# A change to a kernel

A Trainium2 kernel in Tile for eight cores. Each change is traced through the code before it is run; then its result is given, and at the end why.

## The inputs

From the reference program:

~~~python
kernel_name = 'mk_seq_postln_d1_jaxref_r8_49c361'
_drawn_inputs = setup_float32
def setup_float32(seed: int=0):
    np.random.seed(seed)
    _w = jnp.asarray
    def _L0_attn_setup():
        import jax, jax.numpy as jnp
        import numpy as np
        N_HEAD = 16
        N_EMBED = 256
        N_BLOCK = 256
        THETA = 10000.0
        def _rope_cos_sin(n_head, head_dim):
            freqs = THETA ** (-(jnp.arange(0, head_dim, 2, dtype=jnp.float32) / head_dim))
            t = jnp.arange(n_head, dtype=jnp.float32)
            ang = jnp.outer(t, freqs)
            return (jnp.cos(ang)[None, :, None, :], jnp.sin(ang)[None, :, None, :])
        def _apply_rope(x, cos, sin):
            B, H, T, hd = x.shape
            xp = x.reshape(B, H, T, hd // 2, 2)
            a, b = (xp[..., 0], xp[..., 1])
            out = jnp.stack([a * cos - b * sin, a * sin + b * cos], axis=-1)
            return out.reshape(B, H, T, hd)
        key = jax.random.key(0)
        ks = jax.random.split(key, 5)
        E = N_EMBED
        x = jax.random.normal(ks[0], (2, 256, E), dtype=jnp.float32)
        s = 1.0 / np.sqrt(E)
        w_attn = jax.random.normal(ks[1], (E, 3 * E), dtype=jnp.float32) * s
        b_attn = jnp.zeros((3 * E,), dtype=jnp.float32)
        w_proj = jax.random.normal(ks[2], (E, E), dtype=jnp.float32) * s
        b_proj = jnp.zeros((E,), dtype=jnp.float32)
        return {'x': x, 'w_attn': w_attn, 'b_attn': b_attn, 'w_proj': w_proj, 'b_proj': b_proj}
    _L0_attn_in = _L0_attn_setup()
    def _L0_ffn_setup():
        import jax, jax.numpy as jnp
        import numpy as np
        D_MODEL = 256
        FFN = 512
        N_EXPERTS = 8
        TOP_K = 2
        key = jax.random.key(0)
        k1, k2, k3, k4 = jax.random.split(key, 4)
        scale = 0.02
        hidden_states = jax.random.normal(k1, (4, 128, D_MODEL), dtype=jnp.float32)
        router_w = jax.random.normal(k2, (N_EXPERTS, D_MODEL), dtype=jnp.float32) * scale
        ws = jax.random.normal(k3, (N_EXPERTS, 2 * FFN, D_MODEL), dtype=jnp.float32) * scale
        w2s = jax.random.normal(k4, (N_EXPERTS, D_MODEL, FFN), dtype=jnp.float32) * scale
        return {'hidden_states': hidden_states, 'router_w': router_w, 'ws': ws, 'w2s': w2s}
    _L0_ffn_in = _L0_ffn_setup()
    _d = {'L0_attn_x': _L0_attn_in['x'], 'L0_attn_w_attn': _L0_attn_in['w_attn'], 'L0_attn_b_attn': _L0_attn_in['b_attn'], 'L0_attn_w_proj': _L0_attn_in['w_proj'], 'L0_attn_b_proj': _L0_attn_in['b_proj'], 'L0_ffn_router_w': _L0_ffn_in['router_w'], 'L0_ffn_ws': _L0_ffn_in['ws'], 'L0_ffn_w2s': _L0_ffn_in['w2s']}
    _x0 = _d['L0_attn_x']
    _d['L0_attn_x'] = jax.random.normal(jax.random.fold_in(jax.random.key(0), 1), (4, 512, 256), dtype=_x0.dtype)
    del _x0
    return _d
def setup_float32(seed=0):
    import zlib
    import numpy as np
    out = dict(_drawn_inputs(seed))
    spreads = {'L0_attn_b_attn': (0.0, 0.751), 'L0_attn_b_proj': (0.0, 0.1)}
    factors = {'L0_ffn_router_w': 3.812, 'L0_ffn_ws': 3.319, 'L0_ffn_w2s': 3.322}
    for name, (base, spread) in spreads.items():
        noise = np.random.default_rng([zlib.crc32(name.encode()), seed]).standard_normal(out[name].shape)
        drawn = base * np.exp(spread * noise) if base else spread * noise
        out[name] = jnp.asarray(drawn.astype(out[name].dtype))
    for name, factor in factors.items():
        out[name] = (out[name] * factor).astype(out[name].dtype)
    return out
def setup_inputs():
    return {k: jnp.asarray(v).astype(jnp.bfloat16) for k, v in setup_float32(0).items()}
~~~

## The kernel

This version passes the check below.

~~~python
from contextlib import ExitStack
import concourse.bass as bass
from concourse import mybir
BF = mybir.dt.bfloat16
FH = mybir.dt.float16
F32 = mybir.dt.float32
U32 = mybir.dt.uint32
I32 = mybir.dt.int32
ALU = mybir.AluOpType
AX = mybir.AxisListType
ACTF = mybir.ActivationFunctionType
NEG = -1.0e30
EPS = 1e-5
LIM2 = 75.0 * 75.0
H, HD, E, D, T, CAP = 16, 16, 8, 256, 512, 64
def input_shard_spec():
    return {"L0_attn_x": (("core_a", "core_b"), None, None)}
def layernorm(nc, work, dst, src, mhalf):
    stats = work.tile([128, 6], F32, name="stats", tag="stats")
    mv = work.tile([128, 2], F32, name="mv", tag="mv")
    rs = work.tile([128, 1], F32, name="rs", tag="rs")
    nc.vector.bn_stats(stats[:], src)
    nc.vector.bn_aggr(mv[:], stats[:])
    nc.vector.tensor_scalar(rs[:], mv[:, 1:2], EPS, None, op0=ALU.add)
    nc.gpsimd.tensor_tensor(rs[:], rs[:], mhalf[:], op=ALU.pow)
    nc.vector.tensor_scalar(dst, src, mv[:, 0:1], rs[:], op0=ALU.subtract, op1=ALU.mult)
    return rs
class Banks:
    def __init__(self, pool, banks):
        self.pool, self.banks, self.n = pool, banks, 0
    def tile(self, shape, dtype, name, tag=None):
        bank = self.banks[self.n % len(self.banks)]
        self.n += 1
        return self.pool.tile(shape, dtype, name=f"{name}_b{bank}_{self.n}", offset=2048 * bank)
def safe_path(nc, ins, pools, g, res):
    const, work, psS, psM, psO = pools
    x, w_attn, b_attn = ins["L0_attn_x"], ins["L0_attn_w_attn"], ins["L0_attn_b_attn"]
    id_b, ones, brow, wp, rw_sb = g["id_b"], g["ones"], g["brow"], g["wp"], g["rw_sb"]
    wsT, w2T, mhalf, wa = g["wsT"], g["w2T"], g["mhalf"], g["wa"]
    x_sb = const.tile([128, 4, D], BF, name="x_sb")
    h_sp = g["h_sp"]
    for pos, blk in enumerate((h_sp, 1 - h_sp, 3 - h_sp, 2 + h_sp)):
        nc.sync.dma_start(out=x_sb[:, pos, :], in_=x[0, bass.ds(blk * 128, 128), :])
    id_f = const.tile([128, 128], F32, name="id_f")
    nc.gpsimd.tensor_copy(id_f[:], id_b[:])
    rwT = const.tile([128, 2, E], F32, name="rwT_s")
    p = psM.tile([128, 2, E], BF, name="pm", tag="pm")
    for k in range(2):
        nc.tensor.transpose(p[:, k, :], rw_sb[:, k * 128:(k + 1) * 128], id_b[0:E, 0:E])
    nc.vector.tensor_copy(rwT[:], p[:])
    wq_aug = const.tile([128, H, 32], BF, name="wq_aug")
    wk_aug = const.tile([128, H, 32], BF, name="wk_aug")
    nc.vector.memset(wq_aug[:], 0.0)
    nc.vector.memset(wk_aug[:], 0.0)
    ba = b_attn[:].rearrange("(o t h d) -> o t h d", o=1, t=3, h=H)
    nc.sync.dma_start(out=wq_aug[0:1, :, 0:HD], in_=ba[:, 0])
    nc.sync.dma_start(out=wk_aug[0:1, :, 0:HD], in_=ba[:, 1])
    dmask = const.tile([128, 128], BF, name="dmask_s")
    nc.gpsimd.memset(dmask[:], 0.0)
    nc.gpsimd.affine_select(out=dmask[:], in_=dmask[:], pattern=[[-1, 128]], base=0,
                            channel_multiplier=1, compare_op=ALU.is_ge, fill=NEG)
    iota8 = const.tile([128, E], F32, name="iota8")
    nc.gpsimd.iota(iota8[:], pattern=[[1, E]], base=0, channel_multiplier=0,
                   allow_small_or_imprecise_dtypes=True)
    nc.vector.memset(wk_aug[0:1, :, 16:17], 1.0)
    nc.vector.memset(wk_aug[32:33, :, 17:18], 1.0)
    nc.vector.memset(wk_aug[64:65, :, 18:19], 1.0)
    nc.vector.memset(wq_aug[32:33, :, 17:18], 1.0)
    nc.vector.memset(wq_aug[64:65, :, 18:19], 1.0)
    aug_k = const.tile([128, T], BF, name="aug_k")
    aug_q = const.tile([128, 2, 128], BF, name="aug_q")
    nc.vector.memset(aug_k[:], 0.0)
    nc.vector.memset(aug_q[:], 0.0)
    nc.vector.memset(aug_k[0:1, :], 1.0)
    nc.vector.memset(aug_q[0:1, :, :], 1.0)
    nc.vector.memset(aug_q[32:33, 0, :], 1.0)
    nc.vector.memset(aug_q[64:65, 1, :], 1.0)
    flag = const.tile([128, 2, 128], BF, name="flag")
    nc.vector.memset(flag[:], 0.0)
    nc.vector.memset(flag[32:33, 0, :], NEG)
    nc.vector.memset(flag[64:65, 1, :], NEG)
    h_v = g["h_v"]
    flag2 = flag[:].rearrange("p a b -> p (a b)")
    nc.vector.tensor_copy(aug_k[32:33, 128:256], flag2[32:33, bass.ds(h_v * 128, 128)])
    nc.vector.tensor_copy(aug_k[64:65, 384:512], flag2[64:65, bass.ds(h_v * 128, 128)])
    wq = const.tile([128, 2, H, 32], BF, name="wq")
    wk = const.tile([128, 2, H, 32], BF, name="wk")
    nc.vector.memset(wq[:], 0.0)
    nc.vector.memset(wk[:], 0.0)
    for k in range(2):
        nc.vector.tensor_copy(wq[:, k, :, 0:HD], wa[:, k, 0:D].rearrange("p (h d) -> p h d", h=H))
        nc.vector.tensor_copy(wk[:, k, :, 0:HD], wa[:, k, D:2 * D].rearrange("p (h d) -> p h d", h=H))
    xT = const.tile([128, 2, T], BF, name="xT_s")
    for pos in range(4):
        p = psM.tile([128, 2, 128], BF, name="pm", tag="pm")
        for k in range(2):
            nc.tensor.transpose(p[:, k, :], x_sb[:, pos, k * 128:(k + 1) * 128], id_b[:])
        nc.vector.tensor_copy(xT[:, :, pos * 128:(pos + 1) * 128], p[:])
    kT = const.tile([128, 4, T], BF, name="kT_s")
    qT = const.tile([128, 4, 2, 128], BF, name="qT_s")
    xq = xT[:].rearrange("p k (s two t) -> p k s two t", s=2, two=2)
    for c in range(4):
        p = psM.tile([128, T], F32, name="pm", tag="pm")
        for k in range(2):
            nc.tensor.matmul(p[:], wk[:, k, 4 * c:4 * c + 4, :], xT[:, k, :], start=k == 0, stop=False)
        nc.tensor.matmul(p[:], wk_aug[:, 4 * c:4 * c + 4, :], aug_k[:], start=False, stop=True)
        nc.vector.tensor_copy(kT[:, c, :], p[:])
        p = psM.tile([128, 2, 128], F32, name="pm", tag="pm")
        for k in range(2):
            nc.tensor.matmul(p[:], wq[:, k, 4 * c:4 * c + 4, :], xq[:, k, :, 0, :], start=k == 0, stop=False)
        nc.tensor.matmul(p[:], wq_aug[:, 4 * c:4 * c + 4, :], aug_q[:], start=False, stop=True)
        nc.vector.tensor_copy(qT[:, c], p[:])
    v = const.tile([128, 4, H, 17], BF, name="v_s")
    nc.vector.memset(v[:], 16.0)
    for pos in range(4):
        p = psM.tile([128, H, HD], F32, name="pm", tag="pm")
        for k in range(2):
            nc.tensor.matmul(p[:], xT[:, k, pos * 128:(pos + 1) * 128], wa[:, k, 2 * D:3 * D],
                             start=k == 0, stop=False)
        nc.tensor.matmul(p[:], ones[:], brow[:, 2 * D:3 * D], start=False, stop=True)
        nc.vector.tensor_copy(v[:, pos, :, 0:HD], p[:])
    def attention(s):
        n = 2 * (s + 1)
        diag = 2 * s
        negm = work.tile([128, H, 32], BF, name="negm", tag="negm")
        nc.vector.memset(negm[:], 0.0)
        qa = work.tile([128, 4, 128], BF, name="qa", tag="qa")
        o = psO.tile([128, H, 17], F32, name="po", tag="po")
        for c in range(4):
            for half in range(2):
                p = psS.tile([128, 2, 512], F32, name="ps", tag="ps")
                for jj in range(2):
                    r = slice(32 * (2 * half + jj), 32 * (2 * half + jj) + 32)
                    nc.tensor.matmul(p[:, jj, 0:n * 128], qT[r, c, s, :], kT[r, c, 0:n * 128],
                                     start=True, stop=True)
                for jj in range(2):
                    nc.tensor.matmul(p[:, jj, diag * 128:(diag + 1) * 128], id_b[:], dmask[:],
                                     start=False, stop=True, skip_group_check=True)
                hh = 4 * c + 2 * half
                nc.vector.tensor_reduce(negm[:, hh:hh + 2, 16:17], p[:, :, 0:n * 128], axis=AX.X,
                                        op=ALU.max, negate=True)
            p = psM.tile([128, 128], BF, name="pm", tag="pm")
            nc.tensor.transpose(p[:], negm[:, 4 * c:4 * c + 4, :], id_b[:])
            nc.vector.tensor_tensor(qa[:, c, :], p[:], qT[:, c, s, :], op=ALU.add)
        for c in range(4):
            for half in range(2):
                p = psS.tile([128, 2, 512], F32, name="ps", tag="ps")
                for b in range(n):
                    for jj in range(2):
                        r = slice(32 * (2 * half + jj), 32 * (2 * half + jj) + 32)
                        nc.tensor.matmul(p[:, jj, b * 128:(b + 1) * 128], kT[r, c, b * 128:(b + 1) * 128],
                                         qa[r, c, :], start=True, stop=True)
                hh = 4 * c + 2 * half
                pT = work.tile([128, 2, 4, 128], BF, name="pT_s", tag="pT_s")
                nc.scalar.activation(pT[:, :, 0:n, :].rearrange("p h b q -> p h (b q)"), p[:, :, 0:n * 128], ACTF.Exp)
                nc.gpsimd.affine_select(out=pT[:, :, diag, :], in_=pT[:, :, diag, :],
                                        pattern=[[0, 2], [1, 128]], base=0, channel_multiplier=-1,
                                        compare_op=ALU.is_ge, fill=0.0)
                for jj in range(2):
                    for b in range(n):
                        nc.tensor.matmul(o[:, hh + jj, :], pT[:, jj, b, :], v[:, b, hh + jj, :],
                                         start=b == 0, stop=b == n - 1)
        rec = work.tile([128, H, 1], F32, name="rec_s", tag="rec_s")
        nc.vector.reciprocal(rec[:], o[:, :, 16:17])
        on = work.tile([128, H, HD], BF, name="on_s", tag="on_s")
        nc.vector.tensor_tensor(on[:], o[:, :, 0:HD], rec[:].to_broadcast([128, H, HD]), op=ALU.mult)
        oT = work.tile([128, 2, 128], BF, name="oT_s", tag="oT_s")
        p = psM.tile([128, 2, 128], BF, name="pm", tag="pm")
        for k in range(2):
            nc.tensor.transpose(p[:, k, :], on[:, 8 * k:8 * k + 8, :], id_b[:])
        nc.vector.tensor_copy(oT[:], p[:])
        y = psM.tile([128, D], F32, name="pm", tag="pm")
        nc.tensor.matmul(y[:], id_b[:], x_sb[:, 2 * s, :], start=True, stop=False)
        nc.tensor.matmul(y[:], ones[:], brow[:, 3 * D:4 * D], start=False, stop=False)
        for k in range(2):
            nc.tensor.matmul(y[:], oT[:, k, :], wp[:, k, :], start=False, stop=k == 1)
        return y
    x2 = const.tile([128, 2, D], F32, name="x2_s")
    x2T = const.tile([128, 2, 2, 128], BF, name="x2T_s")
    comb = const.tile([128, 2, E], F32, name="comb_s")
    acc = const.tile([128, 2, D], F32, name="acc_s")
    def post(s, y):
        layernorm(nc, work, x2[:, s, :], y[:], mhalf)
        p = psM.tile([128, 2, 128], F32, name="pm", tag="pm")
        for k in range(2):
            nc.tensor.transpose(p[:, k, :], x2[:, s, k * 128:(k + 1) * 128], id_f[:])
        x2f = work.tile([128, 2, 128], F32, name="x2f_s", tag="x2f_s")
        nc.vector.tensor_copy(x2T[:, :, s, :], p[:])
        nc.vector.tensor_copy(x2f[:], p[:])
        lg = psM.tile([128, E], F32, name="pm", tag="pm")
        for k in range(2):
            nc.tensor.matmul(lg[:], x2f[:, k, :], rwT[:, k, :], start=k == 0, stop=k == 1)
        ls = work.tile([128, E], F32, name="ls_s", tag="ls_s")
        nc.vector.tensor_copy(ls[:], lg[:])
        top = work.tile([128, 8], F32, name="top_s", tag="top_s")
        idx = work.tile([128, 8], U32, name="idx_s", tag="idx_s")
        idf = work.tile([128, 2], F32, name="idf_s", tag="idf_s")
        nc.vector.max_with_indices(top[:], idx[:], ls[:])
        nc.vector.tensor_copy(idf[:], idx[:, 0:2])
        dl = work.tile([128, 1], F32, name="dl_s", tag="dl_s")
        w = work.tile([128, 2], F32, name="w_s", tag="w_s")
        nc.vector.tensor_tensor(dl[:], top[:, 0:1], top[:, 1:2], op=ALU.subtract)
        nc.scalar.activation(dl[:], dl[:], ACTF.Tanh, scale=0.5)
        nc.vector.tensor_scalar(w[:, 0:1], dl[:], 0.5, 0.5, op0=ALU.mult, op1=ALU.add)
        nc.vector.tensor_scalar(w[:, 1:2], dl[:], -0.5, 0.5, op0=ALU.mult, op1=ALU.add)
        c2 = work.tile([128, E], F32, name="c2_s", tag="c2_s")
        nc.vector.tensor_scalar(comb[:, s, :], iota8[:], idf[:, 0:1], w[:, 0:1], op0=ALU.is_equal, op1=ALU.mult)
        nc.vector.tensor_scalar(c2[:], iota8[:], idf[:, 1:2], w[:, 1:2], op0=ALU.is_equal, op1=ALU.mult)
        nc.vector.tensor_tensor(comb[:, s, :], comb[:, s, :], c2[:], op=ALU.add)
    def moe(e, s):
        p = psS.tile([128, 2, 4, 128], F32, name="ps", tag="ps")
        for gu in range(2):
            for i in range(4):
                for k in range(2):
                    nc.tensor.matmul(p[:, gu, i, :], wsT(e, k, 4 * gu + i),
                                     x2T[:, k, s, :], start=k == 0, stop=k == 1)
        sg = work.tile([128, 4, 128], BF, name="sg_s", tag="sg_s")
        nc.scalar.activation(sg[:], p[:, 0], ACTF.Silu)
        hT = work.tile([128, 4, 128], BF, name="hT_s", tag="hT_s")
        nc.vector.tensor_tensor(hT[:], p[:, 1], sg[:], op=ALU.mult)
        y = psO.tile([128, D], F32, name="po", tag="po")
        for i in range(4):
            nc.tensor.matmul(y[:], hT[:, i, :], w2T(e, i), start=i == 0, stop=i == 3)
        prev = x2[:, s, :] if e == 0 else acc[:, s, :]
        nc.vector.scalar_tensor_tensor(acc[:, s, :], y[:], comb[:, s, e:e + 1], prev, op0=ALU.mult, op1=ALU.add)
    for s in range(2):
        post(s, attention(s))
    for s in range(2):
        for e in range(E):
            moe(e, s)
    for s in range(2):
        layernorm(nc, work, res[:, s, :], acc[:, s, :], mhalf)
def kernel(tc, ins, outs):
    nc = tc.nc
    x = ins["L0_attn_x"]
    w_attn, b_attn = ins["L0_attn_w_attn"], ins["L0_attn_b_attn"]
    w_proj, b_proj = ins["L0_attn_w_proj"], ins["L0_attn_b_proj"]
    rw, ws, w2s = ins["L0_ffn_router_w"], ins["L0_ffn_ws"], ins["L0_ffn_w2s"]
    out = outs[0]
    with ExitStack() as st:
        const = st.enter_context(tc.sbuf_pool(name="const", bufs=1))
        work = st.enter_context(tc.sbuf_pool(name="work", bufs=2))
        big = st.enter_context(tc.sbuf_pool(name="big", bufs=4))
        psum = st.enter_context(tc.psum_pool(name="psum", bufs=1))
        st.enter_context(tc.manual_schedule())
        def bank(b, shape, dtype, name):
            return psum.tile(shape, dtype, name=name, offset=2048 * b)
        x_nat = const.tile([128, 4, D], BF, name="x_nat")
        nc.sync.dma_start(out=x_nat[:], in_=x[0].rearrange("(n p) d -> p n d", p=128))
        wa = const.tile([128, 2, 3 * D], BF, name="wa")
        wav = w_attn[:, :].rearrange("(k p) f -> p k f", p=128)
        nc.scalar.dma_start(out=wa[:, :, 0:2 * D], in_=wav[:, :, 0:2 * D])
        brow = const.tile([128, 4 * D], BF, name="brow")
        rw_sb = const.tile([E, D], BF, name="rw_sb")
        nc.sync.dma_start(out=rw_sb[:], in_=rw[:, :])
        wp = const.tile([128, 2, D], BF, name="wp")
        nc.sync.dma_start(out=wp[:], in_=w_proj[:, :].rearrange("(k p) f -> p k f", p=128))
        nc.gpsimd.memset(brow[:], 0.0)
        nc.scalar.dma_start(out=wa[:, :, 2 * D:3 * D], in_=wav[:, :, 2 * D:3 * D])
        nc.sync.dma_start(out=brow[0:1, 0:3 * D], in_=b_attn[:].rearrange("(o f) -> o f", o=1))
        nc.sync.dma_start(out=brow[0:1, 3 * D:4 * D], in_=b_proj[:].rearrange("(o f) -> o f", o=1))
        bv = const.tile([128, 1, D], BF, name="bv")
        bp = const.tile([128, 1, D], BF, name="bp")
        nc.scalar.dma_start(out=bv[:, 0], in_=b_attn[2 * D:3 * D].partition_broadcast(128))
        nc.scalar.dma_start(out=bp[:, 0], in_=b_proj[:].partition_broadcast(128))
        wsT_t = [const.tile([128, 2, 2048], BF, name=f"wsT{q}") for q in range(4)]
        w2T_t = [const.tile([128, 4, 512], BF, name=f"w2T{q}") for q in range(4)]
        for q in range(4):
            nc.sync.dma_start_transpose(out=wsT_t[q][:], in_=ws[2 * q:2 * q + 2].rearrange("e f d -> (e f) d"))
            nc.sync.dma_start_transpose(out=w2T_t[q][:], in_=w2s[2 * q:2 * q + 2].rearrange("e d f -> (e d) f"))
        def wsT(e, k, i):
            return wsT_t[e // 2][:, k, (e % 2) * 1024 + i * 128:(e % 2) * 1024 + (i + 1) * 128]
        def w2T(e, i):
            return w2T_t[e // 2][:, i, (e % 2) * D:(e % 2 + 1) * D]
        warm = const.tile([128, 512], BF, name="warm")
        nc.vector.memset(warm[:], 0.0)
        id_b = const.tile([128, 128], BF, name="id_b")
        nc.vector.memset(id_b[:], 1.0)
        ind = const.tile([128, 8, 16], BF, name="ind")
        nc.vector.memset(ind[:], 1.0)
        ind2 = ind[:].rearrange("p a b -> p (a b)")
        mhalf = const.tile([128, 1], F32, name="mhalf")
        nc.vector.memset(mhalf[:], -0.5)
        h_v = nc.vector.snap(nc.vector.partition_id() % 2)
        ones = const.tile([128, 128], BF, name="ones")
        nc.vector.memset(ones[:], 1.0)
        tri = const.tile([128, 128], BF, name="tri")
        nc.vector.memset(tri[:], 1.0)
        v = const.tile([128, 5, H, 17], FH, name="v")
        nc.vector.memset(v[:, 0:4, :, 16:17], 16.0)
        nc.vector.memset(v[:, 4], 0.0)
        lim = const.tile([1, 11], F32, name="lim")
        nc.vector.memset(lim[:, 0:8], float(CAP) + 0.5)
        nc.vector.memset(lim[:, 8:10], -127.5)
        nc.vector.memset(lim[:, 10:11], 256.5)
        tiny = const.tile([128, 1], F32, name="tiny")
        nc.scalar.activation(tiny[:], mhalf[:], ACTF.Exp)
        nc.gpsimd.affine_select(out=id_b[:], in_=id_b[:], pattern=[[-1, 128]], base=0,
                                channel_multiplier=1, compare_op=ALU.is_equal, fill=0.0)
        par_i = const.tile([128, 1], I32, name="par_i")
        nc.gpsimd.iota(par_i[:], pattern=[[0, 1]], base=0, channel_multiplier=1)
        nc.gpsimd.affine_select(out=ind[:], in_=ind[:], pattern=[[-16, 8], [0, 16]], base=0,
                                channel_multiplier=1, compare_op=ALU.is_ge, fill=0.0)
        nc.gpsimd.affine_select(out=ind[:], in_=ind[:], pattern=[[16, 8], [0, 16]], base=15,
                                channel_multiplier=-1, compare_op=ALU.is_ge, fill=0.0)
        id_h = const.tile([128, 128], FH, name="id_h")
        nc.gpsimd.tensor_copy(id_h[:], id_b[:])
        nc.gpsimd.affine_select(out=tri[:], in_=tri[:], pattern=[[1, 128]], base=-1,
                                channel_multiplier=-1, compare_op=ALU.is_ge, fill=0.0)
        iom = const.tile([128, CAP], BF, name="iom")
        nc.gpsimd.iota(iom[:], pattern=[[1, CAP]], base=-128, channel_multiplier=0,
                       allow_small_or_imprecise_dtypes=True)
        wpx = const.tile([128, 2, D + E], FH, name="wpx")
        nc.gpsimd.tensor_copy(wpx[:, :, 0:D], wp[:])
        h_p = nc.tensor.snap(nc.tensor.partition_id() % 2)
        d0 = bank(0, [128, 512], F32, "d0")
        for i in range(7):
            nc.tensor.matmul(d0[:], warm[:, 0:128], warm[:], start=True, stop=True)
        meo = const.tile([128, 2], F32, name="meo")
        nc.vector.tensor_scalar(par_i[:], par_i[:], 16, None, op0=ALU.bitwise_and)
        nc.vector.tensor_scalar(meo[:, 0:1], par_i[:], 8, None, op0=ALU.is_lt)
        nc.vector.tensor_scalar(meo[:, 1:2], par_i[:], 8, None, op0=ALU.is_gt)
        xT = const.tile([128, 2, T], BF, name="xT")
        px = [bank(6 + i, [128, 2, 2, 128], BF, f"px{i}") for i in range(2)]
        for n in range(4):
            for k in range(2):
                nc.tensor.transpose(px[n // 2][:, n % 2, k, :], x_nat[:, n, k * 128:(k + 1) * 128], id_b[:])
        for pos, blk in enumerate((h_v, 1 - h_v, 1 - h_v, h_v)):
            src = px[pos // 2][:, bass.ds(blk, 1)].rearrange("p o k t -> p (o k) t")
            nc.vector.tensor_copy(xT[:, :, pos * 128:(pos + 1) * 128], src)
        rst = const.tile([E, 6], F32, name="rst")
        rmv = const.tile([E, 2], F32, name="rmv")
        rwc = const.tile([E, 2, D], FH, name="rwc")
        rwf = const.tile([E, D], F32, name="rwf")
        bl = const.tile([E, 1], F32, name="bl")
        blf = const.tile([E, E], F32, name="blf")
        bld = const.tile([E, 2, E], FH, name="bld")
        def r0():
            nc.vector.bn_stats(rst[:], rw_sb[:])
            nc.vector.bn_aggr(rmv[:], rst[:])
            prod = const.tile([E, D], F32, name="prod")
            nc.vector.scalar_tensor_tensor(prod[:], rw_sb[:], rmv[:, 0:1], bp[0:E, 0, :], op0=ALU.subtract,
                                           op1=ALU.mult, accum_out=bl[:])
            nc.gpsimd.tensor_scalar(rwf[:], rw_sb[:], rmv[:, 0:1], None, op0=ALU.subtract)
            nc.gpsimd.tensor_copy(rwc[:, 0, :], rwf[:])
            nc.gpsimd.tensor_tensor(rwc[:, 1, :], rwf[:], rwc[:, 0, :], op=ALU.subtract)
            nc.gpsimd.tensor_scalar(blf[:], id_b[0:E, 0:E], bl[:], None, op0=ALU.mult)
            nc.gpsimd.tensor_copy(bld[:, 0, :], blf[:])
            nc.gpsimd.tensor_tensor(bld[:, 1, :], blf[:], bld[:, 0, :], op=ALU.subtract)
        mx = [const.tile([128, 10], BF, name=f"mx{s}") for s in range(2)]
        qz = const.tile([128, 2, 2, 2, 128], FH, name="qz")
        kT = const.tile([128, 2, T], FH, name="kT")
        sqk = const.tile([128, 2, T], BF, name="sqk")
        km2 = const.tile([128, 2], F32, name="km2")
        qm2 = const.tile([128, 2, 2], F32, name="qm2")
        pq = [bank(0, [128, 2, 128], F32, "pq0"), bank(4, [128, 2, 128], F32, "pq1")]
        pqn = [bank(1, [128, 2, 128], F32, "pqn0"), bank(5, [128, 2, 128], F32, "pqn1")]
        pk = [bank(6, [128, T], F32, "pk0"), bank(7, [128, T], F32, "pk1")]
        pkn = [bank(2, [128, T], F32, "pkn0"), bank(3, [128, T], F32, "pkn1")]
        sqq = [const.tile([128, 2, 128], BF, name=f"sqq{s}") for s in range(2)]
        sc = const.tile([128, 1], F32, name="sc")
        ok = const.tile([128, 2], F32, name="ok")
        def q_proj(s):
            for c in range(2):
                for k in range(2):
                    nc.tensor.matmul(pq[s][:, c, :], wa[:, k, 128 * c:128 * (c + 1)],
                                     xT[:, k, 256 * s:256 * s + 128], start=k == 0, stop=False)
                nc.tensor.matmul(pq[s][:, c, :], brow[:, 128 * c:128 * (c + 1)], ones[:], start=False, stop=True)
        def k_proj(c):
            for k in range(2):
                nc.tensor.matmul(pk[c][:], wa[:, k, D + 128 * c:D + 128 * (c + 1)], xT[:, k, :],
                                 start=k == 0, stop=k == 1)
        def v_proj(pv, half):
            for i in range(2):
                pos = 2 * half + i
                for k in range(2):
                    nc.tensor.matmul(pv[:, i], xT[:, k, pos * 128:(pos + 1) * 128], wa[:, k, 2 * D:3 * D],
                                     start=k == 0, stop=k == 1)
        def v_out(pv, half):
            nc.vector.tensor_tensor(v[:, 2 * half:2 * half + 2, :, 0:HD], pv[:],
                                    bv[:].rearrange("p o (h d) -> p o h d", h=H).to_broadcast([128, 2, H, HD]),
                                    op=ALU.add)
        rounds = []
        begun = [False, False]
        def qk(r_no):
            t, kap, qap, dests, diag, s = rounds[r_no]
            p = bank(2 * (r_no % 2), [128, 2, 2, 2, 128], F32, f"ps{r_no}")
            for c in range(2):
                for jj in range(2):
                    r = slice(32 * (2 * t + jj), 32 * (2 * t + jj) + 32)
                    nc.tensor.matmul(p[:, jj, c], kap(r, c), qap(r, c), start=True, stop=True)
            return p
        def ex(r_no, p):
            pT = big.tile([128, 2, 2, 2, 128], BF, name="pT", tag="pT")
            nc.scalar.activation(pT[:], p[:], ACTF.Exp, scale=sc[:] if rounds[r_no][5] else 1.0)
            if rounds[r_no][4]:
                pf = pT[:].rearrange("p a b e q -> p (a b e) q")
                nc.gpsimd.affine_select(out=pf, in_=pf, pattern=[[0, 8], [1, 128]], base=0,
                                        channel_multiplier=-1, compare_op=ALU.is_ge, fill=0.0)
            return pT
        def pv_acc(r_no, pT):
            t, kap, qap, dests, diag, _ = rounds[r_no]
            for c in range(2):
                for jj in range(2):
                    for e in range(2):
                        hh = 8 * c + 4 * t + 2 * jj + e
                        for s, vap in dests:
                            nc.tensor.matmul(o[s][:, hh, :], pT[:, jj, c, e, :], vap(hh),
                                             start=not begun[s], stop=True, skip_group_check=True)
                            begun[s] = True
        def q_of(s):
            return lambda r, c: qz[r, s, c]
        def k_of(pos):
            return lambda r, c: kT[r, c, pos * 128:(pos + 1) * 128]
        kvar = const.tile([128, 2, 128], FH, name="kvar")
        qvar = const.tile([128, 1, 512], FH, name="qvar")
        qvar4 = qvar[:].rearrange("p o (c e t) -> p (o c) e t", c=2, e=2)
        def v_var(s):
            blk = (4 - 3 * h_p, 3 + h_p)[s]
            return lambda hh: v[:, bass.ds(blk, 1), hh, :].rearrange("p o d -> p (o d)")
        def v_of(pos):
            return lambda hh: v[:, pos, hh, :]
        var = [(t, lambda r, c: kvar[r, c], lambda r, c: qvar4[r, c], [(0, v_var(0)), (1, v_var(1))], False, False) for t in range(2)]
        dgB = [(t, k_of(2), q_of(1), [(1, v_of(2))], True, False) for t in range(2)]
        for t in range(2):
            rounds.append((t, k_of(0), q_of(0), [(0, v_of(0))], True, True))
        rounds += var + dgB
        for t in range(2):
            for pos in (0, 1):
                rounds.append((t, k_of(pos), q_of(1), [(1, v_of(pos))], False, False))
        o = [None, None]
        def fill(n):
            for _ in range(n):
                nc.tensor.matmul(o[1][:], warm[:, 0:128], warm[:, 0:H * 17], start=not begun[1], stop=True,
                                 skip_group_check=True)
                begun[1] = True
        def q_sq(s):
            nc.scalar.activation(sqq[s][:], pq[s][:], ACTF.Square)
        q_proj(0)
        q_sq(0)
        q_proj(1)
        q_sq(1)
        k_proj(0)
        nc.scalar.activation(sqk[:, 0, :], pk[0][:], ACTF.Square)
        k_proj(1)
        nc.scalar.activation(sqk[:, 1, :], pk[1][:], ACTF.Square)
        r0()
        for s in range(2):
            nc.tensor.matmul(pqn[s][:], ind2, sqq[s][:], start=True, stop=True)
            nc.vector.tensor_reduce(qm2[:, s], pqn[s][:], axis=AX.X, op=ALU.max)
        for c in range(2):
            nc.tensor.matmul(pkn[c][:], ind2, sqk[:, c, :], start=True, stop=True)
            nc.vector.tensor_reduce(km2[:, c:c + 1], pkn[c][:], axis=AX.X, op=ALU.max)
        for e in range(2):
            nc.scalar.activation(qz[:, 0, :, e, :], pq[0][:], ACTF.Copy, scale=meo[:, e:e + 1])
        for ts in (slice(0, 128), slice(128, T)):
            for c in range(2):
                nc.scalar.copy(kT[:, c, ts], pk[c][:, ts])
        rwcT = const.tile([128, 2, 2, E], FH, name="rwcT")
        wpT = const.tile([128, 2, D], BF, name="wpT")
        p = bank(5, [128, 2, D], BF, "pwp")
        for k in range(2):
            for j in range(2):
                nc.tensor.transpose(p[:, j, k * 128:(k + 1) * 128], wp[:, k, j * 128:(j + 1) * 128], id_b[:])
        nc.scalar.copy(wpT[:], p[:])
        ps = {0: qk(0)}
        p = bank(6, [128, 2, 2, E], FH, "prw")
        for g in range(2):
            for k in range(2):
                nc.tensor.transpose(p[:, g, k, :], rwc[:, g, k * 128:(k + 1) * 128], id_h[0:E, 0:E])
        for c in range(2):
            nc.vector.tensor_scalar(mx[0][:, 8 + c:9 + c], km2[:, c:c + 1], qm2[:, 0, c:c + 1], LIM2,
                                    op0=ALU.mult, op1=ALU.is_le)
        cnt = bank(2, [128, 1], F32, "cnt")
        for c in range(2):
            nc.tensor.matmul(cnt[:], ones[:], mx[0][:, 8 + c:9 + c], start=c == 0, stop=c == 1)
        for c in range(2):
            nc.vector.tensor_scalar(ok[:, c:c + 1], km2[:, c:c + 1], qm2[:, 1, c:c + 1], LIM2,
                                    op0=ALU.mult, op1=ALU.is_le)
        nc.vector.tensor_scalar(sc[:], cnt[:], 255.5, None, op0=ALU.is_gt)
        nc.gpsimd.tensor_copy(mx[1][:, 8:10], ok[:])
        for c in range(2):
            nc.vector.scalar_tensor_tensor(qz[:, 1, c], pq[1][:, c, :].unsqueeze(1).to_broadcast([128, 2, 128]),
                                           ok[:, c:c + 1], meo[:].unsqueeze(2).to_broadcast([128, 2, 128]),
                                           op0=ALU.mult, op1=ALU.mult)
        ps[1] = qk(1)
        nc.vector.tensor_copy(qvar[:], qz[:].rearrange("p s c e t -> p s (c e t)")[:, bass.ds(1 - h_v, 1), :])
        nc.vector.tensor_copy(kvar[:], kT[:, :, bass.ds((3 - 2 * h_v) * 128, 128)])
        o[1] = bank(7, [128, H, 17], F32, "o1")
        fill(2)
        pv0 = bank(5, [128, 2, H, HD], F32, "pv0")
        v_proj(pv0, 0)
        pv1 = bank(4, [128, 2, H, HD], F32, "pv1")
        v_proj(pv1, 1)
        nc.vector.tensor_copy(rwcT[:], p[:])
        o[0] = bank(6, [128, H, 17], F32, "o0")
        v_out(pv0, 0)
        v_out(pv1, 1)
        xb = const.tile([128, 2, D], FH, name="xb")
        def x_own():
            for s, blk in enumerate((h_v, 3 - h_v)):
                nc.vector.tensor_tensor(xb[:, s:s + 1, :], x_nat[:, bass.ds(blk, 1), :], bp[:], op=ALU.add)
        x2h = [const.tile([128, D], FH, name=f"x2h{s}") for s in range(2)]
        frow = const.tile([1, 2, 11], F32, name="frow")
        xg = [const.tile([128, 2, E, CAP], FH, name=f"xg{s}") for s in range(2)]
        wT = [const.tile([128, 4, 128], FH, name=f"wT{s}") for s in range(2)]
        sel = [const.tile([128, E, CAP], BF, name=f"sel{s}") for s in range(2)]
        sw = [const.tile([128, E, CAP], FH, name=f"sw{s}") for s in range(2)]
        on = [const.tile([128, H, HD], FH, name=f"on{s}") for s in range(2)]
        top = [const.tile([128, 8], F32, name=f"top{s}") for s in range(2)]
        rs = [const.tile([128, 1], F32, name=f"rs{s}") for s in range(2)]
        dl = [const.tile([128, 1], F32, name=f"dl{s}") for s in range(2)]
        m1 = [const.tile([128, E], F32, name=f"m1{s}") for s in range(2)]
        mv = [const.tile([128, 2], F32, name=f"mv{s}") for s in range(2)]
        y, oT = [None, None], [None, None]
        def r1(b):
            p = bank(b, [128, 2, E], F32, "pwx")
            for k in range(2):
                for g in range(2):
                    for j in range(2):
                        nc.tensor.matmul(p[:, k, :], wpT[:, j, k * 128:(k + 1) * 128], rwcT[:, g, j, :],
                                         start=g + j == 0, stop=g + j == 2)
            nc.vector.tensor_copy(wpx[:, :, D:D + E], p[:])
        def y_pre(s, b):
            y[s] = bank(b, [128, D + E], F32, f"y{s}")
            nc.tensor.matmul(y[s][:, 0:D], id_h[:], xb[:, s, :], start=True, stop=True)
            for g in range(2):
                for k in range(2):
                    nc.tensor.matmul(y[s][:, D:D + E], xT[:, k, 256 * s:256 * s + 128], rwcT[:, g, k, :],
                                     start=False, stop=True, skip_group_check=True)
                nc.tensor.matmul(y[s][:, D:D + E], ones[0:E, :], bld[:, g, :], start=False, stop=True,
                                 skip_group_check=True)
        def c1_norm(s):
            rec = work.tile([128, H, 1], F32, name="rec", tag="rec")
            nc.vector.reciprocal(rec[:], o[s][:, :, 16:17])
            nc.vector.tensor_tensor(on[s][:], o[s][:, :, 0:HD], rec[:].to_broadcast([128, H, HD]), op=ALU.mult)
        def c2_transpose(s, b):
            p = bank(b, [128, 2, 128], FH, f"po{s}")
            for k in range(2):
                nc.tensor.transpose(p[:, k, :], on[s][:, 8 * k:8 * k + 8, :], id_h[:])
            oT[s] = work.tile([128, 2, 128], FH, name="oT", tag="oT")
            nc.vector.tensor_copy(oT[s][:], p[:])
        def c3_proj(s):
            for k in range(2):
                nc.tensor.matmul(y[s][:], oT[s][:, k, :], wpx[:, k, :], start=False, stop=True, skip_group_check=True)
            lg = y[s][:, D:D + E]
            stats = work.tile([128, 6], F32, name="stats", tag="stats")
            nc.vector.bn_stats(stats[:], y[s][:, 0:D])
            nc.vector.max(top[s][:], lg)
            nc.vector.bn_aggr(mv[s][:], stats[:])
            nc.vector.tensor_scalar(mx[s][:, 0:8], lg, top[s][:, 1:2], None, op0=ALU.is_ge)
            nc.vector.tensor_scalar(rs[s][:], mv[s][:, 1:2], EPS, None, op0=ALU.add)
            nc.gpsimd.tensor_tensor(rs[s][:], rs[s][:], mhalf[:], op=ALU.pow)
        def c4_select(s, b):
            rk = bank(b, [128, E], F32, f"rk{s}")
            nc.tensor.matmul(rk[:], tri[:], mx[s][:, 0:8], start=True, stop=True)
            pos = work.tile([128, E], BF, name="pos", tag="pos")
            nc.vector.scalar_tensor_tensor(pos[:], mx[s][:, 0:8], -128.0, rk[:], op0=ALU.mult, op1=ALU.add)
            def half(hf):
                es = slice(4 * hf, 4 * hf + 4)
                nc.vector.tensor_tensor(sel[s][:, es], pos[:, es].unsqueeze(2).to_broadcast([128, 4, CAP]),
                                        iom[:].unsqueeze(1).to_broadcast([128, 4, CAP]), op=ALU.is_equal)
            half(0)
            c4_top(s)
            nc.vector.tensor_scalar(x2h[s][:], y[s][:, 0:D], mv[s][:, 0:1], rs[s][:], op0=ALU.subtract, op1=ALU.mult)
            half(1)
        def c4_top(s):
            nc.vector.tensor_scalar(m1[s][:], y[s][:, D:D + E], top[s][:, 0:1], None, op0=ALU.is_ge)
            nc.vector.scalar_tensor_tensor(dl[s][:], top[s][:, 0:1], top[s][:, 1:2], rs[s][:],
                                           op0=ALU.subtract, op1=ALU.mult)
        pgs = {}
        def c5_gather(s, hf, b):
            es = slice(4 * hf, 4 * hf + 4)
            pg = bank(b, [128, 2, 4, CAP], F32, f"pg{s}{hf}")
            for k in range(2):
                nc.tensor.matmul(pg[:, k], x2h[s][:, k * 128:(k + 1) * 128], sel[s][:, es], start=True, stop=True)
            pgs[s, hf] = pg
        def c5_copy(s, hf):
            es = slice(4 * hf, 4 * hf + 4)
            if hf == 0:
                nc.vector.tensor_copy(xg[s][:, :, es], pgs[s, hf][:])
            else:
                nc.scalar.copy(xg[s][:, :, es], pgs[s, hf][:])
        ths = [const.tile([128, 1], F32, name=f"th{s}") for s in range(2)]
        def c6_tanh(s):
            nc.scalar.activation(ths[s][:], dl[s][:], ACTF.Tanh, scale=0.5)
        def c6_weights(s):
            th = ths[s]
            wl = work.tile([128, 1], F32, name="wl", tag="wl")
            nc.vector.tensor_scalar(wl[:], th[:], -0.5, 0.5, op0=ALU.mult, op1=ALU.add)
            cw1 = work.tile([128, E], F32, name="cw1", tag="cw1")
            nc.vector.tensor_scalar(cw1[:], m1[s][:], th[:], None, op0=ALU.mult)
            cw = work.tile([128, E], FH, name="cw", tag="cw")
            nc.vector.scalar_tensor_tensor(cw[:], mx[s][:, 0:8], wl[:], cw1[:], op0=ALU.mult, op1=ALU.add)
            nc.gpsimd.tensor_tensor(sw[s][:], sel[s][:], cw[:].unsqueeze(2).to_broadcast([128, E, CAP]), op=ALU.mult)
        def c7_flag(s, b):
            cn = bank(b, [1, 10], F32, f"cn{s}")
            nc.tensor.matmul(cn[:], ones[:, 0:1], mx[s][:], start=True, stop=True)
            nc.vector.tensor_copy(frow[:, s, 0:8], cn[:, 0:8])
            nc.vector.tensor_scalar(frow[:, s, 8:10], cn[:, 8:10], -1.0, None, op0=ALU.mult)
            nc.vector.tensor_reduce(frow[:, s, 10:11], cn[:, 0:8], axis=AX.X, op=ALU.add)
        def c8_weights(s, b):
            p = bank(b, [128, 4, 128], FH, f"pw{s}")
            for q in range(4):
                nc.tensor.transpose(p[:, q, :], sw[s][:, 2 * q:2 * q + 2, :], id_h[:])
            nc.scalar.copy(wT[s][:], p[:])
        hTs, pes = {}, {}
        def gu(s, e, b):
            p = bank(b, [128, 2, 4, CAP], F32, f"pe{s}{e}")
            for g in range(2):
                for i in range(4):
                    for k in range(2):
                        nc.tensor.matmul(p[:, g, i, :], wsT(e, k, 4 * g + i), xg[s][:, k, e, :],
                                         start=k == 0, stop=k == 1)
            pes[s, e] = p
        sgs = {}
        def si(s, e):
            sg = work.tile([128, 4, CAP], BF, name="sg", tag="sg", bufs=6)
            nc.scalar.activation(sg[:], pes[s, e][:, 0], ACTF.Silu)
            sgs[s, e] = sg
        def hm(s, e):
            hT = work.tile([128, 4, CAP], BF, name="hT", tag="hT", bufs=8)
            nc.vector.tensor_tensor(hT[:], pes[s, e][:, 1], sgs[s, e][:], op=ALU.mult)
            hTs[s, e] = hT
        def expert(s, e, b):
            gu(s, e, b)
            si(s, e)
            hm(s, e)
        yss, yes = {}, {}
        def w2(s, q, b):
            ye = bank(b, [128, D], F32, f"ye{s}{q}")
            for i in range(4):
                for e in range(2):
                    nc.tensor.matmul(ye[64 * e:64 * e + 64, :], hTs[s, 2 * q + e][:, i, :], w2T(2 * q + e, i),
                                     start=i == 0, stop=i == 3)
            yes[s, q] = ye
        def ysc(s, q):
            ys = work.tile([128, D], BF, name="ys", tag="ys", bufs=3)
            nc.scalar.copy(ys[:], yes[s, q][:])
            yss[s, q] = ys
        def combine(s, q, acc):
            nc.tensor.matmul(acc[:], wT[s][:, q, :], yss[s, q][:], start=False, stop=True, skip_group_check=True)
        fin = [const.tile([128, D], BF, name=f"fin{s}") for s in range(2)]
        allo = [const.tile([128, 8, D], BF, name=f"allo{s}") for s in range(2)]
        lst = [const.tile([128, 6], F32, name=f"lst{s}") for s in range(2)]
        lmv = [const.tile([128, 2], F32, name=f"lmv{s}") for s in range(2)]
        lrs = [const.tile([128, 1], F32, name=f"lrs{s}") for s in range(2)]
        eps = const.tile([128, 1], F32, name="eps")
        nc.vector.memset(eps[:], EPS)
        def ln2_stats(s, acc):
            nc.vector.bn_stats(lst[s][:], acc[:])
            nc.vector.bn_aggr(lmv[s][:], lst[s][:])
            if s == 0:
                nc.vector.tensor_scalar(lrs[s][:], lmv[s][:, 1:2], EPS, None, op0=ALU.add)
                nc.gpsimd.tensor_tensor(lrs[s][:], lrs[s][:], mhalf[:], op=ALU.pow)
            else:
                nc.scalar.activation(lrs[s][:], lmv[s][:, 1:2], ACTF.Abs_reciprocal_sqrt, bias=eps[:])
        def ln2_apply(s, acc):
            nc.vector.tensor_scalar(fin[s][:], acc[:], lmv[s][:, 0:1], lrs[s][:], op0=ALU.subtract, op1=ALU.mult)
        pTs = {}
        def step(r, mid=None):
            pTs[r] = ex(r, ps[r])
            if r + 2 < len(rounds):
                ps[r + 2] = qk(r + 2)
            if mid:
                mid()
            if r and rounds[r - 1][4]:
                pv_acc(r - 1, pTs[r - 1])
            if not rounds[r][4]:
                pv_acc(r, pTs[r])
        step(0)
        step(1)
        r1(5)
        step(2)
        fill(1)
        x_own()
        step(3)
        fill(1)
        c1_norm(0)
        step(4)
        y_pre(0, 5)
        c2_transpose(0, 4)
        step(5)
        c3_proj(0)
        fill(1)
        step(6)
        c4_select(0, 4)
        fill(1)
        step(7)
        fill(1)
        step(8)
        y_pre(1, 6)
        c5_gather(0, 0, 4)
        c5_copy(0, 0)
        c5_gather(0, 1, 5)
        step(9)
        c6_tanh(0)
        nc.scalar.activation(tiny[:], mhalf[:], ACTF.Silu)
        c5_copy(0, 1)
        c1_norm(1)
        gu(0, 0, 0)
        si(0, 0)
        c2_transpose(1, 7)
        gu(0, 1, 1)
        si(0, 1)
        c6_weights(0)
        hm(0, 0)
        c3_proj(1)
        gu(0, 2, 2)
        si(0, 2)
        hm(0, 1)
        gu(0, 3, 0)
        si(0, 3)
        c4_select(1, 7)
        w2(0, 0, 3)
        ysc(0, 0)
        hm(0, 2)
        gu(0, 4, 1)
        si(0, 4)
        hm(0, 3)
        c6_tanh(1)
        c5_gather(1, 0, 7)
        c5_copy(1, 0)
        c5_gather(1, 1, 5)
        c5_copy(1, 1)
        w2(0, 1, 3)
        ysc(0, 1)
        gu(0, 5, 2)
        si(0, 5)
        hm(0, 4)
        c8_weights(0, 3)
        accA = bank(4, [128, D], F32, "accA")
        nc.tensor.matmul(accA[:], id_h[:], x2h[0][:], start=True, stop=True)
        gu(1, 0, 0)
        si(1, 0)
        hm(0, 5)
        c6_weights(1)
        combine(0, 0, accA)
        combine(0, 1, accA)
        gu(1, 1, 1)
        si(1, 1)
        hm(1, 0)
        w2(0, 2, 3)
        ysc(0, 2)
        gu(1, 2, 2)
        si(1, 2)
        hm(1, 1)
        accB = bank(5, [128, D], F32, "accB")
        nc.tensor.matmul(accB[:], id_h[:], x2h[1][:], start=True, stop=True)
        gu(1, 3, 0)
        si(1, 3)
        hm(1, 2)
        combine(0, 2, accA)
        w2(1, 0, 6)
        ysc(1, 0)
        gu(0, 6, 1)
        si(0, 6)
        hm(1, 3)
        c8_weights(1, 7)
        gu(0, 7, 2)
        si(0, 7)
        hm(0, 6)
        w2(1, 1, 3)
        ysc(1, 1)
        c7_flag(0, 6)
        c7_flag(1, 6)
        over = const.tile([1, 2, 11], F32, name="over")
        nc.vector.tensor_tensor(over[:], frow[:], lim[:].unsqueeze(1).to_broadcast([1, 2, 11]), op=ALU.is_gt)
        bad = const.tile([1, 1], I32, name="bad")
        nc.vector.tensor_reduce(bad[:], over[:], axis=AX.XY, op=ALU.max)
        gu(1, 4, 0)
        si(1, 4)
        hm(0, 7)
        combine(1, 0, accB)
        combine(1, 1, accB)
        gu(1, 5, 1)
        si(1, 5)
        hm(1, 4)
        w2(0, 3, 6)
        ysc(0, 3)
        hm(1, 5)
        gu(1, 6, 2)
        si(1, 6)
        combine(0, 3, accA)
        ln2_stats(0, accA)
        hm(1, 6)
        gu(1, 7, 0)
        si(1, 7)
        w2(1, 2, 3)
        ysc(1, 2)
        hm(1, 7)
        ln2_apply(0, accA)
        combine(1, 2, accB)
        nc.scalar.activation(tiny[:], mhalf[:], ACTF.Abs_reciprocal_sqrt)
        w2(1, 3, 7)
        ysc(1, 3)
        combine(1, 3, accB)
        flag = nc.values_load(bad[0:1, 0:1], min_val=0, max_val=1)
        h_sp = nc.sync.snap(nc.sync.partition_id() % 2)
        with tc.If(flag > 0, preferred_fallthrough_block=False):
            res = const.tile([128, 2, D], FH, name="res")
            g = dict(id_b=id_b, ones=ones, brow=brow, wp=wp, rw_sb=rw_sb, wsT=wsT, w2T=w2T, mhalf=mhalf, wa=wa,
                     h_sp=h_sp, h_v=h_v)
            pools = (const, work, Banks(psum, (0, 2)), Banks(psum, (6, 7)), Banks(psum, (4,)))
            safe_path(nc, ins, pools, g, res)
            nc.vector.tensor_copy(fin[0][:], res[:, 0, :])
            nc.vector.tensor_copy(accB[:], res[:, 1, :])
        ov = out[:, :, :].rearrange("b (k p) f -> k p b f", p=128)
        with tc.collective(replica_groups=[list(range(8))], shared_outs=[a[:] for a in allo], sems=2) as cc:
            for s in range(2):
                if s == 1:
                    ln2_stats(1, accB)
                    ln2_apply(1, accB)
                cc.remote_dma_broadcast_einops(allo[s][:], fin[s][:], remote_sem=cc.sems[s], repeat="R p f -> S p R f")
            for s in range(2):
                cc.wait_inc(cc.sems[s], 16, acquire=[allo[s][:]])
        for s in range(2):
            av = allo[s][:].rearrange("p (b h) f -> h p b f", h=2)
            for hh in range(2):
                blk = hh if s == 0 else 3 - hh
                (nc.sync if s == 0 or hh == 0 else nc.scalar).dma_start(out=ov[blk], in_=av[hh])
~~~

## The check

Each version is built for the chip and then run in the instruction-level simulator with its race detector on. The run must end, and the outputs must be finite and agree with the reference within bounds. A version can fail by a data race, a semaphore race, a deadlock, NaN or inf, wrong values, a read of memory that it has not written, or a refusal by the build. The simulator fills memory that was never written with NaN and refuses most reads of bytes that still belong to an earlier tile. Tile gives a tile its slot at its first write; tiles of one tag take their slots in the order in which the code first writes them, while other ready work may be reordered; a deadlock over slots is found when the kernel is built.

## Change 1, to the kernel above

~~~diff
--- before.py
+++ after.py
@@ -312,7 +312,6 @@
                        allow_small_or_imprecise_dtypes=True)
         wpx = const.tile([128, 2, D + E], FH, name="wpx")
         nc.gpsimd.tensor_copy(wpx[:, :, 0:D], wp[:])
-        h_p = nc.tensor.snap(nc.tensor.partition_id() % 2)
         d0 = bank(0, [128, 512], F32, "d0")
         for i in range(7):
             nc.tensor.matmul(d0[:], warm[:, 0:128], warm[:], start=True, stop=True)
@@ -415,9 +414,10 @@
         kvar = const.tile([128, 2, 128], FH, name="kvar")
         qvar = const.tile([128, 1, 512], FH, name="qvar")
         qvar4 = qvar[:].rearrange("p o (c e t) -> p (o c) e t", c=2, e=2)
+        vvar = const.tile([128, 2, H * 17], FH, name="vvar")
+        vvar4 = vvar[:].rearrange("p s (h d) -> p s h d", h=H)
         def v_var(s):
-            blk = (4 - 3 * h_p, 3 + h_p)[s]
-            return lambda hh: v[:, bass.ds(blk, 1), hh, :].rearrange("p o d -> p (o d)")
+            return lambda hh: vvar4[:, s, hh, :]
         def v_of(pos):
             return lambda hh: v[:, pos, hh, :]
         var = [(t, lambda r, c: kvar[r, c], lambda r, c: qvar4[r, c], [(0, v_var(0)), (1, v_var(1))], False, False) for t in range(2)]
@@ -496,6 +496,9 @@
         o[0] = bank(6, [128, H, 17], F32, "o0")
         v_out(pv0, 0)
         v_out(pv1, 1)
+        vf = v[:].rearrange("p n h d -> p n (h d)")
+        nc.vector.tensor_copy(vvar[:, 0:1, :], vf[:, bass.ds(4 - 3 * h_v, 1), :])
+        nc.vector.tensor_copy(vvar[:, 1:2, :], vf[:, bass.ds(3 + h_v, 1), :])
         xb = const.tile([128, 2, D], FH, name="xb")
         def x_own():
             for s, blk in enumerate((h_v, 3 - h_v)):
@@ -786,15 +789,17 @@
         hm(1, 6)
         gu(1, 7, 0)
         si(1, 7)
+        nc.scalar.activation(tiny[:], mhalf[:], ACTF.Abs_reciprocal_sqrt)
         w2(1, 2, 3)
         ysc(1, 2)
         hm(1, 7)
         ln2_apply(0, accA)
-        combine(1, 2, accB)
-        nc.scalar.activation(tiny[:], mhalf[:], ACTF.Abs_reciprocal_sqrt)
         w2(1, 3, 7)
         ysc(1, 3)
+        combine(1, 2, accB)
         combine(1, 3, accB)
+        ln2_stats(1, accB)
+        ln2_apply(1, accB)
         flag = nc.values_load(bad[0:1, 0:1], min_val=0, max_val=1)
         h_sp = nc.sync.snap(nc.sync.partition_id() % 2)
         with tc.If(flag > 0, preferred_fallthrough_block=False):
@@ -803,14 +808,11 @@
                      h_sp=h_sp, h_v=h_v)
             pools = (const, work, Banks(psum, (0, 2)), Banks(psum, (6, 7)), Banks(psum, (4,)))
             safe_path(nc, ins, pools, g, res)
-            nc.vector.tensor_copy(fin[0][:], res[:, 0, :])
-            nc.vector.tensor_copy(accB[:], res[:, 1, :])
+            for s in range(2):
+                nc.gpsimd.tensor_copy(fin[s][:], res[:, s, :])
         ov = out[:, :, :].rearrange("b (k p) f -> k p b f", p=128)
         with tc.collective(replica_groups=[list(range(8))], shared_outs=[a[:] for a in allo], sems=2) as cc:
             for s in range(2):
-                if s == 1:
-                    ln2_stats(1, accB)
-                    ln2_apply(1, accB)
                 cc.remote_dma_broadcast_einops(allo[s][:], fin[s][:], remote_sem=cc.sems[s], repeat="R p f -> S p R f")
             for s in range(2):
                 cc.wait_inc(cc.sems[s], 16, acquire=[allo[s][:]])
~~~

### Trace

1. The hunks, in order:
   - The `h_p` snap on the PE is removed.
   - New SBUF tile `vvar` `[128, 2, 272]` FH. `v_var(s)` now returns a static slice of it instead of `v[:, bass.ds(blk, 1), hh, :]`.
   - Two VectorE copies from `v` to `vvar`, placed after `v_out(pv1, 1)`.
   - The `tiny` Abs_reciprocal_sqrt activation moves ahead of `w2(1, 2, 3)`. `combine(1, 2, accB)` moves after `ysc(1, 3)`. `ln2_stats(1, accB)` and `ln2_apply(1, accB)` move before the flag load.
   - The conditional block now writes `fin[0]` and `fin[1]` from `res` with GpSimd. The writes of `fin[0]` by VectorE and of `accB` go.
   - The statistics inside the collective loop go.

2. Does any use of `h_p` remain? Its only reader was `blk = (4 - 3 * h_p, 3 + h_p)[s]`, which is deleted. `h_v` is snapped on VectorE and `h_sp` on sync; both stay and neither depends on `h_p`.

3. Are the same blocks selected? For parity 0, `4 - 3 * h_v` is 4 and `3 + h_v` is 3. For parity 1 they are 1 and 4. These equal the old PE selections, and all lie inside the five blocks of `v`. The copies run on VectorE, the engine that owns `h_v`, so the register belongs to the reading engine.

4. Shapes: `vf` is `[128, 5, 272]`, since the 16 by 17 inner dims are contiguous. Each source slice is `[128, 1, 272]`, and so is `vvar[:, 0:1, :]` or `vvar[:, 1:2, :]`. `vvar4[:, s, hh, :]` is `[128, 17]`, matching `o[s][:, hh, :]`. Dtype stays FH, so the matmul operand types are unchanged. Both copy operands are in SBUF and legal for VectorE, and partitions come from dim 0 throughout.

5. Could the copies read unwritten bytes of `v`? Blocks 0 to 3 receive column 16 from `nc.vector.memset(v[:, 0:4, :, 16:17], 16.0)` and columns 0 to 15 from `v_out` of halves 0 and 1. Block 4 is fully zeroed by `nc.vector.memset(v[:, 4], 0.0)`. All those writes precede the copies in program order, so Tile records the dependencies. Every element of `vvar` is then written.

6. Who reads `vvar` first? `rounds` holds two diagonal rounds at indices 0 and 1, then `var` at 2 and 3. `step(2)` calls `pv_acc(1)` and then `pv_acc(2)`, whose `vap(hh)` reads `vvar`. `step(2)` is traced after the copies, so the PE read gets a wait on VectorE. `step(3)` reads it likewise, and no later round does. The tile is written once, so nothing overwrites it under a reader.

7. Can the added VectorE copies close a cycle with the PE? They need only the two `v_out` results, which need `v_proj` into banks 5 and 4. The PE issues both projections before `step(0)`. The next VectorE work is `wpx` in `r1(5)`, whose PE matmuls come after `step(1)`, and `step(1)` does not read `vvar`. No edge leads back.

8. Space: `vvar` adds 2 × 272 × 2 = 1088 bytes per partition. The largest residents are `wsT_t` at 32 KiB and `w2T_t` at 16 KiB, and the other tiles are a few KiB each, so small growth against roughly 208 KiB raises no concern.

9. Tail, PE order: `w2(1,2)` into bank 3, `w2(1,3)` into bank 7, then `combine(1,2)` and `combine(1,3)`. `w2(1,3)` needs `hTs[1,6]` and `hTs[1,7]`; both `hm` calls precede it. Bank 7 last held `pw1`, read by the ACT copy in `c8_weights(1, 7)` well before. Bank 3 last held `ye11`, read by `ysc(1,1)`.

10. Does holding `yss[1,2]` longer exhaust `ys` with `bufs=3`? First writes run (0,0), (0,1), (0,2), (1,0), (1,1), (0,3), (1,2), (1,3), so the slots are 0, 1, 2, 0, 1, 2, 0, 1. `ysc(1,3)` takes slot 1 from (1,1), whose `combine(1, 1, accB)` was issued before `w2(0, 3, 6)`. The unread (1,2) sits in slot 0. There is no wait on a later instruction, so the suspected slot deadlock does not exist.

11. ACT order: `si(1,7)` is the last Silu of the fast path, then the `tiny` activation, then the copies of `ysc`, then the reciprocal square root in `ln2_stats(1)`. The Trainium skill says copy appears in every table set and that a load is placed before any activation needing one. Moving the warm-up therefore affects time, not values. `tiny` has no reader.

12. Are the statistics complete at the new place? `combine(1,0)`, `(1,1)`, `(1,2)` and `(1,3)` all precede `bn_stats(lst[1][:], acc[:])` on `accB` in bank 5. VectorE computes `lmv[1]`, ACT writes `lrs[1]`, and VectorE reads it in `ln2_apply`. Each crossing is a tracked dependency. The PE writes nothing more to bank 5, so no same-bank collision arises.

13. In the conditional block, `Banks` uses offsets 0 and 2 (two banks each), 6, 7 and 4. Bank 5 is untouched. The prior holders of the used banks have been traced with their readers: `pe17` in bank 0 by `hm(1,7)`, `ye13` in bank 7 by `ysc(1,3)`, `accA` in bank 4 by `ln2_apply(0)`.

14. Can the branch leave wrong data in `fin`? `layernorm(..., res[:, s, :], ...)` already yields the final normalized value. Formerly half 1 was normalized again through `accB`; that second pass is gone together with the post-branch `ln2_apply`. When taken, the branch overwrites both `fin` tiles after the fast writes, a write-after-write from VectorE to GpSimd that Tile tracks. When not taken, both hold the fast result. GpSimd touches `fin` and `res`, both SBUF, so the PSUM ban does not apply.

15. Does the broadcast see the final `fin`? Both broadcasts are traced after the block and read `fin[s]`, so they depend on the VectorE and GpSimd writes. The sems and the `wait_inc` amounts are unchanged. `allo` is still acquired for both halves before the output DMAs.

16. Could the earlier half-1 normalization create NaN when the branch will be taken? `sc` and `ok` zero the logits past the limit, so exponentials stay bounded, and EPS keeps the square root positive. The half-0 result was already formed there under the same conditions.

17. Weighing these: no fault was found. The riskiest new access is the PE read of `vvar` in round 2. It is closed by the two `nc.vector.tensor_copy(vvar[...])` lines, traced before `step(2)` over a fully written `v`. Next is the GpSimd overwrite of `fin`, closed by the tracked dependency ahead of the broadcast. The forecast is that the version passes.

Verdict before the run: it passes the check (chance of passing: 90 in 100).

### Result

The version passed the check.

## Why change 1 passed

A near version read memory that it had not written, or went out of bounds:

~~~text
concourse.bass_interp.WorkerFailure: Worker process crashed during simulation: 1 (exit code 1), 2 (exit code 1), 3 (exit code 1), 4 (exit code 1), 6 (exit code 1), 7 (exit code 1), 8 (exit code 1)
Worker 1 raised RuntimeError: Attempt to read data for sbuf tensor fin1_358 (id: 87) accessed memory that's uninitialized
(The other workers' errors are in this exception's `raised`, and on stderr.)
~~~

From that version to this one:

~~~diff
--- before.py
+++ after.py
@@ -790,12 +790,15 @@
         gu(1, 7, 0)
         si(1, 7)
+        nc.scalar.activation(tiny[:], mhalf[:], ACTF.Abs_reciprocal_sqrt)
         w2(1, 2, 3)
         ysc(1, 2)
         hm(1, 7)
         ln2_apply(0, accA)
-        nc.scalar.activation(tiny[:], mhalf[:], ACTF.Abs_reciprocal_sqrt)
         w2(1, 3, 7)
         ysc(1, 3)
+        combine(1, 2, accB)
         combine(1, 3, accB)
+        ln2_stats(1, accB)
+        ln2_apply(1, accB)
         flag = nc.values_load(bad[0:1, 0:1], min_val=0, max_val=1)
         h_sp = nc.sync.snap(nc.sync.partition_id() % 2)
~~~

Half 1 could most easily have broken. This change removes `ln2_stats(1, accB)` and `ln2_apply(1, accB)` from the collective loop, yet `cc.remote_dma_broadcast_einops(allo[s][:], fin[s][:], ...)` still reads `fin[1]`. The only other writer is `nc.gpsimd.tensor_copy(fin[s][:], res[:, s, :])`, inside `tc.If(flag > 0, ...)`. The unconditional `ln2_apply(1, accB)` ahead of the flag load keeps it right: `fin[1]` is written on both paths, and the branch, when taken, overwrites it before the broadcast.

The near version lacked those two calls as well as `combine(1, 2, accB)`. Its message, on worker 1, is a read of "sbuf tensor fin1_358" that is "uninitialized". The only remaining writer there stood in the conditional block, so that block likely was not taken on that worker; the errors of the other workers are not printed. The missing `combine(1, 2, accB)` would have left one pair of experts out of half 1, but no run shows that.

The deciding rule comes from the code and the message: a buffer read after a conditional block needs a writer on the path that skips it. The earlier kernel was protected by the calls in the loop at `s == 1`.

On a chip. No chip run of this version is shown, and a pass in the simulator leaves that open.

The trace in hindsight. Step 14 decided it, with "When not taken, both hold the fast result", supported by step 12.

- Step 7 is false in "The next VectorE work is `wpx`": `nc.vector.memset(eps[:], EPS)` comes between, without effect on the cycle argument. It is also false in "They need only the two `v_out` results": the copies also read what the two memsets of `v` wrote, as step 5 says; those are earlier VectorE work, so again no cycle arises.
- Step 13 is false in "have been traced with their readers": it names holders of banks 0, 7 and 4, while those of 1, 2 and 6 are traced nowhere.
- Step 16 is false in "zero the logits past the limit": the `var` rounds carry False, so `ex` uses scale 1.0, and at parity 1 `qvar` copies `qz[:, 0]`, which is not multiplied by `ok`.

The result settles the slot and bank doubts in the build and the simulator only; no run shown is known to have taken the conditional block.

To carry over. When a change moves a buffer's last computation across a conditional block, check that the path that skips the block still writes every buffer read after it, here `fin[1]` before the broadcast.
